# A change to a kernel

A Trainium2 kernel in raw Bass. Each change is traced through the code before it is run; then its result is given, and at the end why.

## The inputs

From the reference program:

~~~python
kernel_name = 'mk_gnn_preln_d4_gnn_r8_c51b7b'
~~~

The reference program's inputs, by name, type and shape:

~~~text
x: float32 [12500, 64]
src: int32 [400000]
dst: int32 [400000]
edge_attr_16: float32 [400000, 16]
edge_attr_64: float32 [400000, 64]
L0_gnn_W_l: float32 [64, 64]
L0_gnn_b_l: float32 [64]
L0_gnn_W_r: float32 [64, 64]
L0_gnn_b_r: float32 [64]
L0_gnn_W_e: float32 [16, 64]
L0_gnn_att: float32 [4, 16]
L0_gnn_bias: float32 [64]
L0_gnn_gamma: float32 [64]
L0_gnn_beta: float32 [64]
L1_gnn_W1: float32 [128, 64]
L1_gnn_b1: float32 [64]
L1_gnn_W2: float32 [64, 64]
L1_gnn_b2: float32 [64]
L2_gnn_W_att1: float32 [144, 144]
L2_gnn_b_att1: float32 [144]
L2_gnn_W_att2: float32 [1, 144]
L2_gnn_b_att2: float32 [1]
L2_gnn_W_lin: float32 [64, 64]
L2_gnn_b_lin: float32 [64]
L2_gnn_W_ih: float32 [192, 64]
L2_gnn_b_ih: float32 [192]
L2_gnn_W_hh: float32 [192, 64]
L2_gnn_b_hh: float32 [192]
L3_gnn_W1: float32 [64, 128]
L3_gnn_b1: float32 [128]
L3_gnn_ln_g: float32 [128]
L3_gnn_ln_b: float32 [128]
L3_gnn_W2: float32 [128, 64]
L3_gnn_b2: float32 [64]
L3_gnn_eps: float32 [1]
~~~

## The kernel

This version passes the check below. Parts that the changes do not touch are left out, as marked.

~~~python
from contextlib import ExitStack, contextmanager
import numpy as np
import concourse.bass as bass
from concourse import mybir
F32 = mybir.dt.float32
BF16 = mybir.dt.bfloat16
I32 = mybir.dt.int32
I16 = mybir.dt.int16
ALU = mybir.AluOpType
ACT = mybir.ActivationFunctionType
AX = mybir.AxisListType
P = 128
D = 64
DE = 16
T = 4
GE = T * P
SLOTS = 4
ATT = 2 * D + DE
# ... lines 19 to 22 left out
CB = 25
# ... lines 24 to 27 left out
LOW = 2.0 ** 99
# ... lines 29 to 31 left out
HEADS = 4
def at_least(eng, sem, value):
    if not isinstance(value, int) or value > 0:
        eng.wait_ge(sem, value)
def steps(eng, n, body, unroll=SLOTS, end=0, fill=None, filled=0):
# ... lines 37 to 53 left out
def before(g, k, r, by=1):
    return (g - by, (k - by) % SLOTS, r if k >= by else r - 1)
def after(g, k, r, unroll=SLOTS):
    return (g + 1, (k + 1) % unroll, r if k < unroll - 1 else r + 1)
def stage(f, lag, n, g, k, r, unroll=SLOTS):
    if not isinstance(g, int) or 0 <= g - lag < n:
        f(g - lag, (k - lag) % unroll, r + (k - lag) // unroll)
def pipeline(eng, n, body, late, unroll=SLOTS, fill=None, filled=0):
    steps(eng, n, body, unroll, end=1, fill=fill, filled=filled)
    for g in range(n, n + late):
        body(g, g % unroll, g // unroll)
# ... lines 65 to 74 left out
    def body(*at):
        for f, lag in stages:
            stage(f, lag, n, *at, unroll=2)
# ... lines 78 to 94 left out
    def body(j, u, i):
        for f, lag in stages:
            if not isinstance(j, int) or 0 <= j - lag < n:
                f(j - lag, (u - lag) % 2, i + (u - lag) // 2)
# ... lines 99 to 111 left out
def settle(eng):
    eng.nop(nofuse=True)
# ... lines 114 to 118 left out
ROWS = {}
for _name, _n in (("att", D), ("bias", D), ("gamma", D), ("beta", D), ("b2_l1", D), ("w_att2", ATT), ("b_att2", 1),
                  ("ln_g", 2 * D), ("ln_b", 2 * D), ("b2_l3", D), ("eps", 1)):
    ROWS[_name] = slice(ROWS["_end"] if ROWS else 0, (ROWS["_end"] if ROWS else 0) + _n)
    ROWS["_end"] = ROWS[_name].stop
def program(nc, x, src, dst, ea16, ea64, rowvec, wtab0, w_e, wtab1, w2, wtab2, watt_e, wgru, bgru, w1, w3, out):
    N, E = x.shape[0], src.shape[0]
    NBLK = -(-N // P)
    NB = NBLK + NBLK % 2
    assert E % (P * SORT_T) == 0 and NB < P and D == x.shape[1]
    NG = (E + NBLK * (GE - 1)) // GE
    NG = -(-NG // AHEAD) * AHEAD
    NT = (E + NBLK * (P - 1)) // P
    NT = -(-NT // (SLOTS * T)) * (SLOTS * T)
    EPP = E // P
    last_rows = N - P * (NBLK - 1)
    with ExitStack() as top:
        def dram(name, shape, dt=F32):
            return nc.dram_tensor(name, shape, dt).ap()
        def sb_in(ctx, name, shape, dt=F32):
            return ctx.enter_context(nc.sbuf_tensor(name, shape, dt))
        def ps_in(ctx, name, shape, dt=F32):
            return ctx.enter_context(nc.psum_tensor(name, shape, dt))
        held = []
        def sem_in(ctx, name):
            held.append(nc.alloc_semaphore(name))
            return held[-1]
# ... lines 146 to 172 left out
        identb = sb("identb", [P, P], BF16)
        iota_b = sb("iota_b", [P, P], BF16)
        pcol = sb("pcol", [P, 1])
        X = sb("X", [P, NB, D])
        H = sb("H", [P, NB, D])
        hw = H[:].rearrange("p b d -> p (b d)")
        blk = sb("blk", [P, NG], I32)
        rows = sb("rows", [P, ROWS["_end"]])
# ... lines 181 to 243 left out
        with phase() as ctx:
# ... lines 245 to 324 left out
            with nc.Block() as block:
# ... lines 326 to 389 left out
                def _(dve):
# ... lines 391 to 445 left out
                    for b in range(NB):
                        dve.wait_ge(s_pc[b % PIECES], 16 * (b // PIECES + 1))
                        at_least(dve, s_pu, b - 1)
                        dve.tensor_scalar(mask[:, b % 2, 0:SUB], piece[:, b % PIECES, :], node_id[:, b:b + 1], None, ALU.is_lt, ALU.add,
                                          accum_out=below_in[:, b:b + 1]).then_inc(s_pu, 1)
# ... lines 451 to 538 left out
                    lo, hi_, at0, ok, ok2, here, there = (cb[:, k:k + 1] for k in range(7))
# ... lines 540 to 598 left out
        ACC = sb("ACC", [P, NB + 1, HEADS * (D // HEADS + 1)])
        accw = ACC[:].rearrange("p b c -> p (b c)")
        Ein = lent(0, 2 * CB * D, F32).rearrange("p (k c d) -> p k c d", k=2, c=CB)
        G = lent(2 * CB * D, 3 * CB * D, F32).rearrange("p (k c d) -> p k c d", k=3, c=CB)
# ... lines 603 to 616 left out
        def in_place_of_h(ctx, *buffers):
# ... lines 618 to 661 left out
        def node_rows(layer, weights, gathered, kept, fold=False):
            NP = NB // 2
            with phase() as ctx:
# ... lines 665 to 674 left out
                with nc.Block() as block:
# ... lines 676 to 696 left out
                    def _(dve):
# ... lines 698 to 701 left out
                        def copy(j, k, r):
                            at_least(dve, s_t, j - 1)
                            settle(dve)
                            dve.tensor_copy(hb[:, k], H[:, bass.ds(j * 2, 2), :]).then_inc(s_hb, 1)
                        in_pairs(dve, NP, (copy, 0))
                    @block.tensor
                    def _(pe):
# ... lines 709 to 711 left out
                        def turn(j, k, r):
                            pe.wait_ge(s_hb, j + 1)
                            at_least(pe, s_hT, j - 1)
                            settle(pe)
                            for c in range(2):
                                mm = pe.transpose(ps_t[0:D, k, c * P:(c + 1) * P], hb[:, k, c, :], ident[:])
                            mm.then_inc(s_t, 1)
# ... lines 719 to 786 left out
        def target_attention():
            C = D // HEADS
            VC = C + 1
            F = HEADS * VC
            with phase() as ctx:
# ... lines 792 to 795 left out
                mo = sb_in(ctx, "t_mo", [P, 2, CB, HEADS])
# ... lines 797 to 806 left out
                ps_z = ps_in(ctx, "t_ps_z", [P, 5, 512])
# ... lines 808 to 821 left out
                att = rows[:, ROWS["att"]]
                def by_head(v, q):
                    return v[q].rearrange("p (h k c) -> p h k c", h=HEADS, k=VC)
                with nc.Block() as block:
# ... lines 826 to 849 left out
                        def body(*at):
                            stage(sources, -1, NCB, *at, unroll=COLS_U)
                            stage(loads, 0, NCB, *at, unroll=COLS_U)
                            stage(lambda *a: fill.load(sp, *a), 0, NCB, *at, unroll=COLS_U)
                            stage(stores, 2, NCB, *at, unroll=COLS_U)
# ... lines 855 to 862 left out
                        def body(g, k, r):
                            gathers(pool, G, tab0, idx, s_i, s_V, s_g, fill, g, k, r)
# ... lines 865 to 867 left out
                    def _(dve):
# ... lines 869 to 903 left out
                        def maxima(g, k, r):
# ... lines 905 to 934 left out
                        def body(*at):
                            stage(scores, 0, NCB, *at, unroll=COLS_U)
                            stage(maxima, 0, NCB, *at, unroll=COLS_U)
                            stage(spread, -1, NCB, *at, unroll=COLS_U)
                            stage(sums, 0, NCB, *at, unroll=COLS_U)
# ... lines 940 to 942 left out
                    def _(pe):
                        pe.wait_ge(s_w, 16 * 5)
                        def turn(g, k, r):
                            pe.wait_ge(s_a[k % 2], used(k, r, 2) * 16)
                            at_least(pe, s_eaT, g)
                            settle(pe)
                            for t in range(5):
                                mm = pe.transpose(ps_t[0:5 * DE, t * P:(t + 1) * P], eab[:, k % 2, t * 5:(t + 1) * 5, :], ident[:])
                            mm.then_inc(s_t, 1)
# ... lines 952 to 957 left out
                        def body(*at):
                            stage(turn, 0, NCB, *at, unroll=COLS_U)
                            stage(feature_rows, 0, NCB, *at, unroll=COLS_U)
                        by_columns(pe, NCB, body, 0)
                    @block.scalar
                    def _(act):
# ... lines 964 to 975 left out
                        def features(g, k, r):
                            act.wait_ge(s_t, g + 1)
                            at_least(act, s_z, g)
                            act.copy(eaT[:], ps_t[0:5 * DE, 0:5 * P]).then_inc(s_eaT, 1)
                        def weights(g, k, r):
                            act.wait_ge(s_dl, g + 1)
                            act.activation(by_head(V, k % 2)[:, :, C, 1:CW], dl[:], ACT.Exp).then_inc(s_p, 1)
                        def rescale(g, k, r):
# ... lines 984 to 994 left out
                        def body(*at):
                            stage(node_part, -1, NCB, *at, unroll=COLS_U)
                            stage(flags, -1, NCB, *at, unroll=COLS_U)
                            stage(features, -1, NCB, *at, unroll=COLS_U)
                            stage(weights, 0, NCB, *at, unroll=COLS_U)
                            stage(rescale, 0, NCB, *at, unroll=COLS_U)
                            stage(turned, 0, NCB, *at, unroll=COLS_U)
                            stage(lambda *a: fill.keys(act, *a), -2, NCB, *at, unroll=COLS_U)
# ... lines 1003 to 1083 left out
        def target_maximum():
# ... lines 1085 to 1087 left out
            with phase() as ctx:
# ... lines 1089 to 1099 left out
                ps_m = ps_in(ctx, "m_ps_m", [P, 2048])
# ... lines 1101 to 1110 left out
                with nc.Block() as block:
# ... lines 1112 to 1130 left out
                        def body(*at):
                            stage(sources, -1, NCB, *at, unroll=COLS_U)
                            stage(loads, 0, NCB, *at, unroll=COLS_U)
                            stage(lambda *a: fill.load(sp, *a), 0, NCB, *at, unroll=COLS_U)
                            stage(stores, 2, NCB, *at, unroll=COLS_U)
# ... lines 1136 to 1143 left out
                        def body(g, k, r):
                            gathers(pool, G, tab1, idx, s_i, s_z, s_g, fill, g, k, r)
# ... lines 1146 to 1178 left out
                        def body(*at):
                            stage(add, 0, NCB, *at, unroll=COLS_U)
                            stage(scan, 1, NCB, *at, unroll=COLS_U)
                            stage(spread, -1, NCB, *at, unroll=COLS_U)
# ... lines 1183 to 1185 left out
                    def _(pe):
                        pe.wait_ge(s_w, 32)
                        def turn(g, k, r, j):
                            at_least(pe, s_zT, g * NR2 + (j - 1))
                            settle(pe)
                            for i, pair in enumerate(rounds[j]):
                                n = 2 if 2 * pair + 1 < CB else 1
                                mm = pe.transpose(ps_t[0:n * D, j % 2, i * P:(i + 1) * P], zr[k % 2][:, 2 * pair:2 * pair + n, :], ident[:])
                            mm.then_inc(s_t, 1)
# ... lines 1195 to 1213 left out
                    def _(act):
                        def node_part(g, k, r):
# ... lines 1216 to 1219 left out
                            act.copy(Xv[q].rearrange("p (d c) -> p c d", c=CW)[:, 1:CW, :], Ein[:, q]).then_inc(s_xv, 1)
                        def flags(g, k, r):
# ... lines 1222 to 1225 left out
                            act.copy(Fl[q].rearrange("p (d c) -> p d c", c=CW)[:, :, 1:CW], bcast(flp[:, q], 1, D)).then_inc(s_F, 1)
# ... lines 1227 to 1231 left out
                        def copies(g, k, r):
                            for j in range(NR2):
# ... lines 1234 to 1237 left out
                                act.copy(zT[:, j % 2, 0:n], ps_t[:, j % 2, 0:n]).then_inc(s_zT, 1)
                        def messages(g, k, r):
# ... lines 1240 to 1243 left out
                            act.copy(Mv[q].rearrange("p (d c) -> p c d", c=CW)[:, 1:CW, :], ps_m[:, 0:CB * D].rearrange("p (c d) -> p c d", c=CB)).then_inc(s_mv, 1)
                        def turned(g, k, r):
# ... lines 1246 to 1249 left out
                            act.copy(So[:, q], Mv[q].rearrange("p (d c) -> p c d", c=CW)[:, 1:CW, :]).then_inc(s_So, 1)
# ... lines 1251 to 1258 left out
                        act.wait_ge(s_set, 4)
# ... lines 1260 to 1308 left out
        def node_tables(layer, weights, width, n_gather, table, fold=False):
# ... lines 1310 to 1312 left out
            with phase() as ctx:
# ... lines 1314 to 1324 left out
                with nc.Block() as block:
                    @block.sync
                    def _(sp):
                        sp.dma_start(w[:], weights).then_inc(s_w, 16)
# ... lines 1329 to 1339 left out
                    def _(dve):
                        dve.memset(hT[D:D + 1], 1.0).then_inc(s_one, 1)
                        if fold:
                            dve.wait_ge(s_w, 16)
                            dve.tensor_tensor(w[0:D, D:2 * D], w[0:D, D:2 * D], w[0:D, 0:D], ALU.subtract).then_inc(s_fold, 1)
                        def copy(j, k, r):
                            at_least(dve, s_t, j - 1)
                            settle(dve)
                            dve.tensor_copy(hb[:, k], H[:, bass.ds(j * 2, 2), :]).then_inc(s_hb, 1)
                        def keep(j, k, r):
# ... lines 1350 to 1352 left out
                            made = ps_w[:, k, :, n_gather:width]
# ... lines 1354 to 1357 left out
                            dve.tensor_tensor(rest[:], made, part[0], ALU.subtract).then_inc(s_r, 1)
# ... lines 1359 to 1363 left out
                            dve.tensor_tensor(part[2], rest[:], part[1], ALU.subtract).then_inc(s_pt, 1)
                        in_pairs(dve, NP, (copy, -2), (keep, 0))
                    @block.tensor
                    def _(pe):
# ... lines 1368 to 1370 left out
                        def turn(j, k, r):
                            pe.wait_ge(s_hb, j + 1)
                            at_least(pe, s_hT, j - 1)
                            settle(pe)
                            for c in range(2):
                                mm = pe.transpose(ps_t[0:D, k, c * P:(c + 1) * P], hb[:, k, c, :], ident[:])
                            mm.then_inc(s_t, 1)
                        def rows_of(j, k, r):
# ... lines 1379 to 1382 left out
                            for c in range(2):
                                mm = pe.matmul(ps_w[:, k, c, 0:width], hT[:, k, c, :], w[:], start=True, stop=True)
                            mm.then_inc(s_mm, 1)
                        in_pairs(pe, NP, (turn, -1), (rows_of, 0))
                    @block.scalar
                    def _(act):
                        def turned(j, k, r):
                            act.wait_ge(s_t, j + 1)
                            at_least(act, s_mm, j - 1)
                            act.copy(hT[0:D, k], ps_t[0:D, k, 0:2 * P].rearrange("d (c p) -> d c p", c=2)).then_inc(s_hT, 1)
                        def stage_rows(j, k, r):
                            act.wait_ge(s_mm, j + 1)
                            at_least(act, s_out[k], r * 16)
                            act.copy(staged[:, k], ps_w[:, k, :, 0:n_gather]).then_inc(s_st, 1)
# ... lines 1397 to 1400 left out
        def source_attention():
            U = AHEAD
            width, VC = ATT, D + 1
            GW = VC + DE
            PT = PT2
            att = rows[:, ROWS["w_att2"]]
            tpb = T // 2
            with phase() as ctx:
                def sbl(name, shape, dt=F32):
                    return sb_in(ctx, f"a_{name}", shape, dt)
# ... lines 1411 to 1417 stand in the diff
                ohN = sbl("ohN", [P, SLOTS, GE], BF16)
# ... lines 1419 to 1447 stand in the diff
                s_g = [sem_in(ctx, f"a_gathered{k}") for k in range(U)]
                def uses(k, r, slots=SLOTS):
                    return r * (U // slots) + (k // slots + 1)
                with nc.Block() as block:
                    @block.sync
                    def _(sp):
                        sp.wait_ge(s_wz, 1)
                        sp.dma_start(w[0:D, :], wtab2[0:D, 0:ATT]).then_inc(s_w, 16)
                        sp.dma_start(w[VC:GW, :], watt_e).then_inc(s_w, 16)
                        def edges(g, k, r):
# ... lines 1458 to 1462 left out
                            sp.dma_start(rs[:, k], rec[bass.ds(g * GE, GE), :].rearrange("(p t) c -> p t c", p=P)).then_inc(s_ld[k], 16)
                        def keys_out(g, k, r):
                            sp.wait_ge(s_lo, g + 1)
                            settle(sp)
                            sp.dma_start(keyc[bass.ds(g * GE, GE)].rearrange("(p t) -> p t", p=P), lo16[:, k]).then_inc(s_out[k], 16)
                        def keys_in(g, k, r):
# ... lines 1469 to 1471 left out
                            settle(sp)
                            sp.dma_start(row[:, k % 2], keyc[bass.ds(g * GE, GE)].partition_broadcast(P)).then_inc(s_row[k % 2], 16)
                        def body(*at):
                            stage(edges, 0, NG, *at, unroll=U)
                            stage(keys_out, 1, NG, *at, unroll=U)
                            stage(keys_in, 2, NG, *at, unroll=U)
# ... lines 1478 to 1484 stand in the diff
                            settle(pool)
                            for t in range(T):
                                pool.indirect_dma_start(G[:, k, t, 0:D], None, tab3,
                                                        bass.IndirectOffsetOnAxis(ap=rs[:, k, t, 1:2], axis=0)).then_inc(s_g[k], 16)
                        steps(pool, NG, body, unroll=U)
# ... lines 1490 to 1498 stand in the diff
                            at_least(dve, s_pen, g - SLOTS + 1)
# ... lines 1500 to 1563 stand in the diff
                        def turn(g, k, r):
                            pe.wait_ge(s_eac, g + 1)
                            pe.wait_ge(s_g[k], (r + 1) * (16 * T))
                            at_least(pe, s_gT, g)
                            settle(pe)
                            for t in range(T):
                                mm = pe.transpose(ps_t[0:GW, t * P:(t + 1) * P], G[:, k, t, :], ident[:])
# ... lines 1571 to 1622 stand in the diff
                            act.wait_ge(s_ld[k], (r + 1) * 16)
                            at_least(act, s_oh, g - U + 1)
                            settle(act)
                            act.copy(lo[:, k], rs[:, k, :, 0])
                            at_least(act, s_out[k], r * 16)
                            settle(act)
                            act.copy(lo16[:, k], rs[:, k, :, 0]).then_inc(s_lo, 1)
                        def features(g, k, r):
                            at_least(act, s_t, g - U + 1)
                            act.copy(G[:, k, :, VC:GW], ea_in[:, k]).then_inc(s_eac, 1)
                        def turned(g, k, r):
                            act.wait_ge(s_t, g + 1)
                            at_least(act, s_z, g - 1)
                            act.copy(gT[:, k % 2], ps_t[0:GW, :]).then_inc(s_gT, 1)
                        def penalty(g, k, r):
                            act.wait_ge(s_ohN, g + 1)
# ... lines 1639 to 1686 stand in the diff
                tab = lent(0, 2 * NT, I32).rearrange("p (o n) -> p o n", o=2)
                rs = sb_in(ctx, "g_rs", [P, SLOTS, T, REC], I32)
                ea = rs[:].bitcast(F32)[:, :, :, EA64:EA64 + D]
                G = sb_in(ctx, "g_G", [P, SLOTS, T, D])
                lo = sb_in(ctx, "g_lo", [P, T])
                oh = sb_in(ctx, "g_oh", [P, 2, T, P])
                z = sb_in(ctx, "g_z", [P, 2, T, D])
                zr = sb_in(ctx, "g_zr", [P, 2, T, D])
                ps_a = ps_in(ctx, "g_ps_a", [P, 2, T, P])
                ps_e = ps_in(ctx, "g_ps_e", [P, 2, 512])
                s_tab, s_lo, s_oh, s_e, s_z, s_zr, s_acc, s_done = (sem_in(ctx, "g_" + n) for n in (
                    "tables", "local_key", "onehot", "features_moved", "rows_added", "messages", "tile_sums", "tile_done"))
                s_ld = [sem_in(ctx, f"g_edges_landed{k}") for k in range(SLOTS)]
                s_g = [sem_in(ctx, f"g_gathered{k}") for k in range(SLOTS)]
                with nc.Block() as block:
                    @block.sync
                    def _(sp):
# ... lines 1704 to 1706 left out
                        def body(g, k, r):
                            at_least(sp, s_e, g - SLOTS + 1)
                            at_least(sp, s_lo, g - SLOTS + 1)
# ... lines 1710 to 1712 left out
                            for t in range(T // 2):
                                e = sp.value_load(tab[0:1, 1, bass.ds(g * T + t, 1)], min_val=0, max_val=(NG * T - 1) * P)
# ... lines 1715 to 1717 left out
                    def _(pool):
                        def body(g, k, r):
                            at_least(pool, s_z, g - SLOTS + 1)
                            pool.wait_ge(s_ld[k], (r + 1) * (16 * T))
                            settle(pool)
                            for t in range(T):
                                pool.indirect_dma_start(G[:, k, t, :], None, tab3,
                                                        bass.IndirectOffsetOnAxis(ap=rs[:, k, t, 1:2], axis=0)).then_inc(s_g[k], 16)
                        steps(pool, NGT, body)
                    @block.vector
                    def _(dve):
                        dve.wait_ge(s_tab, 32)
                        def group(g, k, r):
                            q = k % 2
                            dve.wait_ge(s_ld[k], (r + 1) * (16 * T))
                            at_least(dve, s_oh, g)
                            dve.tensor_copy(lo[:], rs[:, k, :, 0]).then_inc(s_lo, 1)
                            dve.wait_ge(s_lo, g + 1)
                            at_least(dve, s_acc, g - 1)
                            for t in range(T):
                                ins = dve.tensor_scalar(oh[:, q, t, :], iota_b[:], lo[:, t:t + 1], None, ALU.is_equal)
                            ins.then_inc(s_oh, 1)
# ... lines 1740 to 1742 left out
                            dve.tensor_tensor(z[:, q], ps_e[:, q, 0:T * D].rearrange("p (t d) -> p t d", t=T), G[:, k], ALU.add).then_inc(s_z, 1)
                        def keep(g, k, r):
                            for t in range(T):
                                blk_t = dve.value_load(tab[0:1, 0, bass.ds(g * T + t, 1)], min_val=0, max_val=NB)
                                acc = ACC[:, bass.ds(blk_t, 1), 0:D].rearrange("p a c -> p (a c)")
                                if t == 0:
                                    dve.wait_ge(s_acc, g + 1)
                                at_least(dve, s_done, g * T + t)
                                dve.tensor_tensor(acc, acc, ps_a[:, k % 2, t, 0:D], ALU.add).then_inc(s_done, 1)
                        def body(g, k, r):
                            group(g, k, r)
                            if not (isinstance(g, int) and g == 0):
                                keep(g - 1, (k - 1) % SLOTS, r if k else r - 1)
                        steps(dve, NGT, body)
                        keep(NGT - 1, SLOTS - 1, NGT // SLOTS - 1)
                    @block.scalar
                    def _(act):
                        act.wait_ge(s_tab, 32)
                        def upper_half(g, k, r):
                            at_least(act, s_e, g - SLOTS + 1)
# ... lines 1763 to 1769 left out
                        def features(g, k, r):
                            act.wait_ge(s_ld[k], (r + 1) * (16 * T))
                            at_least(act, s_z, g - 1)
                            settle(act)
                            act.copy(ps_e[:, k % 2, 0:T * D].rearrange("p (t d) -> p t d", t=T), ea[:, k]).then_inc(s_e, 1)
# ... lines 1775 to 1778 left out
                        def body(*at):
                            stage(features, -1, NGT, *at)
                            stage(relu, 0, NGT, *at)
                            stage(upper_half, -3, NGT, *at)
# ... lines 1783 to 1787 left out
                    def _(pe):
                        def body(g, k, r):
                            q = k % 2
                            pe.wait_ge(s_oh, g + 1)
# ... lines 1792 to 1795 left out
                            mm.then_inc(s_acc, 1)
                        steps(pe, NGT, body)
        def finish_gat():
            with phase() as ctx:
# ... lines 1800 to 1802 left out
                junk = sb_in(ctx, "b_junk", [P, P])
                epsc = sb_in(ctx, "b_eps", [P, 1])
                ps = ps_in(ctx, "b_ps", [P, 2, 512])
                s_v, s_sum, s_tot, s_std0, s_std, s_pre, s_gelu = (sem_in(ctx, "b_" + n) for n in (
# ... lines 1807 to 1809 left out
                acc = ACC[:, 0:NB, :].rearrange("p b (h c) -> p b h c", h=HEADS)
                C = D // HEADS
                with nc.Block() as block:
                    @block.vector
                    def _(dve):
# ... lines 1815 to 1822 left out
                        do(dve.tensor_tensor(O, O, bcast(rows[:, ROWS["bias"]], 1, NB), ALU.add))
# ... lines 1824 to 1826 left out
                        dve.tensor_reduce(small[:, 0], O.rearrange("p b d -> p d b"), AX.X, ALU.add).then_inc(s_sum, 1)
# ... lines 1828 to 1834 left out
                        dve.tensor_reduce(small[:, 2], Q.rearrange("p b d -> p d b"), AX.X, ALU.add).then_inc(s_sum, 1)
# ... lines 1836 to 1846 left out
                    def _(pe):
                        for i in range(2):
                            pe.wait_ge(s_sum, i + 1)
                            pe.matmul(ps[:, i, 0:D], ones[:], small[:, 2 * i], start=True, stop=True).then_inc(s_tot, 1)
                    @block.scalar
                    def _(act):
                        act.wait_ge(s_std0, 1)
                        act.activation(small[:, 0], small[:, 3], ACT.Sqrt, bias=epsc[:]).then_inc(s_std, 1)
                        act.wait_ge(s_pre, 1)
                        act.activation(Q, O, ACT.Gelu).then_inc(s_gelu, 1)
        def finish_gru():
            with phase() as ctx:
                w = sb_in(ctx, "r_w", [P, 5 * D])
                bias = sb_in(ctx, "r_bias", [2, 5 * D])
# ... lines 1861 to 1882 left out
                with nc.Block() as block:
# ... lines 1884 to 1898 left out
                    def _(dve):
# ... lines 1900 to 1926 left out
                        def copy(j, k, r):
                            at_least(dve, s_t, j - 1)
                            settle(dve)
                            dve.tensor_copy(hm[:, k, :, 0:D], at(H, j)).then_inc(s_cp, 1)
                            dve.tensor_copy(hm[:, k, :, D:2 * D], at(ACC, j)).then_inc(s_cp, 1)
# ... lines 1932 to 1937 left out
                        def blend(j, k, r):
# ... lines 1939 to 1950 left out
                            for c in range(2):
                                b = j * 2 + c
                                ins = dve.scalar_tensor_tensor(d[:, c], d[:, c], rd[:, 1, bass.ds(b, 1)], H[:, bass.ds(b, 1), :].rearrange("p a d -> p (a d)"),
# ... lines 1954 to 1960 left out
                    def _(pe):
# ... lines 1962 to 1967 left out
                        def turn(j, k, r):
                            pe.wait_ge(s_cp, j * 2 + 2)
                            at_least(pe, s_hmT, j - 1)
                            settle(pe)
                            for c in range(2):
                                mm = pe.transpose(ps_t[:, k, c * P:(c + 1) * P], hm[:, k, c, :], ident[:])
                            mm.then_inc(s_t, 1)
# ... lines 1975 to 1997 left out
        def finish_gine():
            DD = 2 * D
            with phase() as ctx:
# ... lines 2001 to 2015 left out
                with nc.Block() as block:
# ... lines 2017 to 2025 left out
                    def _(dve):
# ... lines 2027 to 2035 left out
                        def keep(j, k, r):
                            dve.wait_ge(s_mm, j + 1)
                            settle(dve)
                            dve.tensor_copy(room[:, bass.ds(j * 2, 2), 0:DD], ps_w[:, k]).then_inc(s_y, 1)
# ... lines 2040 to 2149 left out
def laid_out(i):
# ... lines 2151 to 2154 left out
    w1, att, hh = f("L1_gnn_W1"), f("L2_gnn_W_att1").T, f("L2_gnn_W_hh").T
# ... lines 2156 to 2189 left out
~~~

## The check

Each version is built for the chip and then run in the instruction-level simulator with its race detector on. The run must end, and the outputs must be finite and agree with the reference within bounds. A version can fail by a data race, a semaphore race, a deadlock, NaN or inf, wrong values, a read of memory that it has not written, or a refusal by the build. The simulator fills memory that was never written with NaN and refuses most reads of bytes that still belong to an earlier tile.

## Change 1, to the kernel above

~~~diff
--- before.py
+++ after.py
@@ -1411,7 +1411,12 @@
                 w = sbl("w_in", [GW, width])
                 rs = sbl("rs", [P, U, T, REC], I32)
                 ea_in = rs[:].bitcast(F32)[:, :, :, EA16:EA16 + DE]
-                G, oh = in_place_of_h(ctx, ("a_G", U, GW), ("a_oh", SLOTS, P))
+                taken = T * (U * GW + SLOTS * P)
+                assert taken + NG <= NB * D
+                G = hw[:, 0:T * U * GW].rearrange("p (k t c) -> p k t c", k=U, t=T)
+                oh = hw[:, T * U * GW:taken].rearrange("p (k t c) -> p k t c", k=SLOTS, t=T)
+                same = hw[:, taken:taken + NG]
+                less = sbl("less", [P, NG])
                 lo = sbl("lo", [P, U, T])
                 lo16 = sbl("lo16", [P, U, T], BF16)
                 row = sbl("row", [P, 2, GE], BF16)
@@ -1419,29 +1424,28 @@
                 pen = sbl("pen", [P, 2, GE], BF16)
                 gT = sbl("gT", [GW, 2, GE])
                 z = sbl("z", [P, T, width], BF16)
-                ss = sbl("ss", [P, T])
-                lg = sbl("lg", [P, T])
-                hi = sbl("hi", [P, T], BF16)
+                ss = sbl("ss", [P, 2, T])
+                lg = sbl("lg", [P, SLOTS, T])
+                hi = sbl("hi", [P, 2, T], BF16)
                 junk = sbl("junk", [P, GE], BF16)
-                mn = sbl("mn", [P, 1], BF16)
+                mn = sbl("mn", [P, 2], BF16)
                 mo = sbl("mo", [P, 2])
                 corr = sbl("corr", [P, SLOTS])
-                dd = sbl("dd", [P, T])
-                p = sbl("p", [P, T])
-                M = sbl("M", [P, NB + 1])
+                dd = sbl("dd", [P, 2, T])
+                p = sbl("p", [P, 2, T])
                 ps_t = ps_in(ctx, "a_ps_t", [P, GE])
-                ps_z = ps_in(ctx, "a_ps_z", [P, 2, 512])
+                ps_z = ps_in(ctx, "a_ps_z", [P, 2, 2, 512])
                 ps_lb = ps_in(ctx, "a_ps_lb", [P, GE])
                 ps_m = ps_in(ctx, "a_ps_m", [P, 512])
-                ps_a = ps_in(ctx, "a_ps_a", [P, 2, 512])
-                zv = [ps_z[:, b, 0:tpb * width].rearrange("p (t c) -> p t c", t=tpb) for b in range(2)]
+                ps_a = ps_in(ctx, "a_ps_a", [P, 512])
+                zv = [[ps_z[:, q, b, 0:tpb * width].rearrange("p (t c) -> p t c", t=tpb) for b in range(2)] for q in range(2)]
                 lbv = ps_lb[:].rearrange("n (p t) -> n t p", t=T)
                 (s_w, s_wz, s_set, s_lo, s_eac, s_t, s_gT, s_ohN, s_pen, s_z, s_sum, s_hi, s_lg, s_lb, s_mn,
-                 s_mo, s_mb, s_corr, s_me, s_d0, s_d, s_p, s_oh, s_acc, s_done) = (sem_in(ctx, "a_" + n) for n in (
+                 s_mo, s_corr, s_me, s_d0, s_d, s_p, s_oh, s_acc, s_done, s_same) = (sem_in(ctx, "a_" + n) for n in (
                     "weights", "weights_zero", "maxima_and_ones_set", "local_keys", "ea_together", "inputs_turned", "inputs_ready", "onehot_nodes",
                     "penalty", "edge_rows", "score_sums", "score_high", "score", "scores_spread",
-                    "new_max", "old_max", "max_stored", "rescale", "edge_max", "score_less_max", "exponent", "weight", "onehot_weighted",
-                    "group_sums", "group_done"))
+                    "new_max", "old_max", "rescale", "edge_max", "score_less_max", "exponent", "weight", "onehot_weighted",
+                    "group_sums", "group_done", "same_block"))
                 s_ld = [sem_in(ctx, f"a_edges_landed{k}") for k in range(U)]
                 s_out = [sem_in(ctx, f"a_keys_stored{k}") for k in range(U)]
                 s_row = [sem_in(ctx, f"a_keys_spread{k}") for k in range(2)]
@@ -1478,7 +1482,7 @@
                         pipeline(sp, NG, body, 2, unroll=U)
                     @block.gpsimd
                     def _(pool):
-                        pool.wait_ge(s_set, 2)
+                        pool.wait_ge(s_set, 3)
                         def body(g, k, r):
                             pool.wait_ge(s_ld[k], (r + 1) * 16)
                             at_least(pool, s_acc, g - U + 1)
@@ -1490,9 +1494,13 @@
                     @block.vector
                     def _(dve):
                         dve.memset(w[:], 0.0).then_inc(s_wz, 1)
-                        dve.memset(M[:], -LOW).then_inc(s_set, 1)
+                        dve.memset(mo[:], -LOW).then_inc(s_set, 1)
                         dve.memset(G[:, :, :, D:VC], 1.0).then_inc(s_set, 1)
-                        dve.wait_ge(s_set, 2)
+                        dve.memset(same[:, 0:1], 0.0).then_inc(s_set, 1)
+                        dve.tensor_tensor(same[:, 1:NG], blk[:, 1:NG], blk[:, 0:NG - 1], ALU.is_equal).then_inc(s_same, 1)
+                        dve.wait_ge(s_set, 3)
+                        dve.wait_ge(s_same, 1)
+                        dve.tensor_scalar(less[:], same, LOW, -LOW, ALU.mult, ALU.add).then_inc(s_same, 1)
                         def onehots(g, k, r):
                             dve.wait_ge(s_row[k % 2], uses(k, r, 2) * 16)
                             at_least(dve, s_me, g - SLOTS + 1)
@@ -1500,64 +1508,60 @@
                             settle(dve)
                             dve.tensor_scalar(ohN[:, k % SLOTS], row[:, k % 2], pcol[:], None, ALU.is_equal).then_inc(s_ohN, 1)
                         def scores(g, k, r):
+                            q = k % 2
                             dve.wait_ge(s_z, g + 1)
                             at_least(dve, s_sum, g * 2)
-                            at_least(dve, s_lg, g)
-                            at_least(dve, s_hi, g)
+                            at_least(dve, s_lg, g - 1)
+                            at_least(dve, s_hi, g - 1)
                             settle(dve)
                             for t in range(T):
-                                ins = dve.scalar_tensor_tensor(z[:, t, :], zv[t // tpb][:, t % tpb, :], 0.0, att, ALU.max, ALU.mult, accum_out=ss[:, t:t + 1])
+                                ins = dve.scalar_tensor_tensor(z[:, t, :], zv[q][t // tpb][:, t % tpb, :], 0.0, att, ALU.max, ALU.mult,
+                                                               accum_out=ss[:, q, t:t + 1])
                                 if t % tpb == tpb - 1:
                                     ins.then_inc(s_sum, 1)
                         def weighted(g, k, r):
                             dve.wait_ge(s_p, g + 1)
                             at_least(dve, s_acc, g - SLOTS + 1)
                             for t in range(T):
-                                ins = dve.tensor_scalar(oh[:, k % SLOTS, t, :], iota_b[:], lo[:, k, t:t + 1], p[:, t:t + 1], ALU.is_equal, ALU.mult)
+                                ins = dve.tensor_scalar(oh[:, k % SLOTS, t, :], iota_b[:], lo[:, k, t:t + 1], p[:, k % 2, t:t + 1], ALU.is_equal, ALU.mult)
                             ins.then_inc(s_oh, 1)
-                        def block_of(g):
-                            return dve.value_load(blk[0:1, bass.ds(g, 1)], min_val=0, max_val=NB)
-                        def maxima(g, k, r, b):
+                        def maxima(g, k, r):
+                            q = k % 2
                             dve.wait_ge(s_lb, g + 1)
                             dve.wait_ge(s_pen, g + 1)
                             dve.wait_ge(s_mo, g + 1)
-                            at_least(dve, s_mb, g)
-                            at_least(dve, s_me, g)
+                            at_least(dve, s_me, g - 1)
+                            at_least(dve, s_corr, g - 1)
+                            at_least(dve, s_mn, g)
                             settle(dve)
-                            dve.tensor_tensor_reduce(junk[:], ps_lb[:], pen[:, k % 2], 1.0, mo[:, k % 2:k % 2 + 1], ALU.add, ALU.max, mn[:]).then_inc(s_mn, 1)
+                            dve.tensor_tensor_reduce(junk[:], ps_lb[:], pen[:, q], 1.0, mo[:, q:q + 1], ALU.add, ALU.max, mn[:, q:q + 1]).then_inc(s_mn, 1)
                         def exponents(g, k, r):
+                            q = k % 2
                             dve.wait_ge(s_me, g + 1)
                             dve.wait_ge(s_lg, g + 1)
-                            at_least(dve, s_p, g)
+                            at_least(dve, s_p, g - 1)
                             settle(dve)
-                            dve.tensor_tensor(dd[:], lg[:], ps_m[:, 0:T], ALU.subtract).then_inc(s_d0, 1)
+                            dve.tensor_tensor(dd[:, q], lg[:, k % SLOTS], ps_m[:, 0:T], ALU.subtract).then_inc(s_d0, 1)
                             dve.wait_ge(s_d0, g + 1)
-                            dve.tensor_scalar(dd[:], dd[:], 70.0, None, ALU.min).then_inc(s_d, 1)
-                        def keep(g, k, r, b):
+                            dve.tensor_scalar(dd[:, q], dd[:, q], 70.0, None, ALU.min).then_inc(s_d, 1)
+                        def keep(g, k, r):
+                            b = dve.value_load(blk[0:1, bass.ds(g, 1)], min_val=0, max_val=NB)
                             acc = ACC[:, bass.ds(b, 1), 0:VC].rearrange("p a c -> p (a c)")
                             dve.wait_ge(s_corr, g + 1)
                             dve.wait_ge(s_acc, g + 1)
                             at_least(dve, s_done, g)
                             settle(dve)
-                            dve.scalar_tensor_tensor(acc, acc, corr[:, k % SLOTS:k % SLOTS + 1], ps_a[:, k % 2, 0:VC], ALU.mult, ALU.add).then_inc(s_done, 1)
-                        blocks = [None] * U
-                        def body(g, k, r):
-                            at = (g, k, r)
+                            dve.scalar_tensor_tensor(acc, acc, corr[:, k % SLOTS:k % SLOTS + 1], ps_a[:, 0:VC], ALU.mult, ALU.add).then_inc(s_done, 1)
+                        def body(*at):
                             stage(scores, 0, NG, *at, unroll=U)
-                            stage(weighted, 1, NG, *at, unroll=U)
+                            stage(maxima, 1, NG, *at, unroll=U)
+                            stage(exponents, 2, NG, *at, unroll=U)
+                            stage(keep, 4, NG, *at, unroll=U)
                             stage(onehots, -2, NG, *at, unroll=U)
-                            older = None
-                            if not isinstance(g, int) or g >= 2:
-                                older = blocks[k - 2] if k >= 2 else block_of(g - 2)
-                            if not isinstance(g, int) or g < NG:
-                                blocks[k] = block_of(g)
-                                maxima(g, k, r, blocks[k])
-                            if older is not None:
-                                keep(g - 2, (k - 2) % U, r + (k - 2) // U, older)
-                            stage(exponents, 0, NG, *at, unroll=U)
+                            stage(weighted, 2, NG, *at, unroll=U)
                         onehots(0, 0, 0)
                         onehots(1, 1, 0)
-                        pipeline(dve, NG, body, 2, unroll=U)
+                        pipeline(dve, NG, body, 4, unroll=U)
                     @block.tensor
                     def _(pe):
                         pe.wait_ge(s_w, 32)
@@ -1571,52 +1575,54 @@
                             mm.then_inc(s_t, 1)
                         def feature_rows(g, k, r):
                             pe.wait_ge(s_gT, g + 1)
-                            for b in range(2):
-                                at_least(pe, s_sum, g * 2 - 1 + b)
-                                for t in range(b * tpb, (b + 1) * tpb):
-                                    pe.matmul(zv[b][:, t % tpb, :], gT[:, k % 2, t * P:(t + 1) * P], w[:], start=(t % tpb == 0), stop=False)
+                            at_least(pe, s_sum, (g - 1) * 2)
+                            settle(pe)
+                            for t in range(T):
+                                pe.matmul(zv[k % 2][t // tpb][:, t % tpb, :], gT[:, k % 2, t * P:(t + 1) * P], w[:], start=(t % tpb == 0), stop=False)
                         def key_rows(g, k, r):
                             blk_g = pe.value_load(blk[0:1, bass.ds(g, 1)], min_val=0, max_val=NB)
                             pe.wait_ge(s_ohN, g + 1)
                             for t in range(T):
                                 for i in range(3):
-                                    mm = pe.matmul(zv[t // tpb][:, t % tpb, :], ohN[:, k % SLOTS].rearrange("n (p t) -> n t p", t=T)[:, t, :],
+                                    mm = pe.matmul(zv[k % 2][t // tpb][:, t % tpb, :], ohN[:, k % SLOTS].rearrange("n (p t) -> n t p", t=T)[:, t, :],
                                                    PT[:, bass.ds(blk_g, 1), i, 0:width].rearrange("p a c -> p (a c)"),
                                                    start=False, stop=(i == 2 and t % tpb == tpb - 1))
                             mm.then_inc(s_z, 1)
                         def spread(g, k, r):
                             pe.wait_ge(s_hi, g + 1)
                             at_least(pe, s_mn, g)
+                            settle(pe)
                             for t in range(T):
-                                mm = pe.matmul(lbv[:, t, :], hi[:, t:t + 1].broadcast_to([P, P]), identb[:], start=True, stop=True)
+                                mm = pe.matmul(lbv[:, t, :], hi[:, k % 2, t:t + 1].broadcast_to([P, P]), identb[:], start=True, stop=True)
                             mm.then_inc(s_lb, 1)
                         def edge_maxima(g, k, r):
                             pe.wait_ge(s_mn, g + 1)
                             at_least(pe, s_d0, g)
+                            settle(pe)
                             for t in range(T):
-                                mm = pe.matmul(ps_m[:, t:t + 1], ohN[:, k % SLOTS].rearrange("n (p t) -> n t p", t=T)[:, t, :], mn[:],
+                                mm = pe.matmul(ps_m[:, t:t + 1], ohN[:, k % SLOTS].rearrange("n (p t) -> n t p", t=T)[:, t, :], mn[:, k % 2:k % 2 + 1],
                                                start=True, stop=True)
                             mm.then_inc(s_me, 1)
                         def node_sums(g, k, r):
                             pe.wait_ge(s_oh, g + 1)
-                            at_least(pe, s_done, g - 1)
+                            at_least(pe, s_done, g)
+                            settle(pe)
                             for t in range(T):
-                                mm = pe.matmul(ps_a[:, k % 2, 0:VC], oh[:, k % SLOTS, t, :], G[:, k, t, 0:VC],
+                                mm = pe.matmul(ps_a[:, 0:VC], oh[:, k % SLOTS, t, :], G[:, k, t, 0:VC],
                                                start=(t == 0), stop=(t == T - 1))
                             mm.then_inc(s_acc, 1)
                         def body(*at):
                             stage(feature_rows, -1, NG, *at, unroll=U)
                             stage(spread, 0, NG, *at, unroll=U)
+                            stage(edge_maxima, 1, NG, *at, unroll=U)
                             stage(key_rows, -1, NG, *at, unroll=U)
-                            stage(edge_maxima, 0, NG, *at, unroll=U)
-                            stage(node_sums, 1, NG, *at, unroll=U)
-                            stage(turn, -3, NG, *at, unroll=U)
+                            stage(node_sums, 3, NG, *at, unroll=U)
+                            stage(turn, -2, NG, *at, unroll=U)
                         turn(0, 0, 0)
+                        turn(1, 1, 0)
                         feature_rows(0, 0, 0)
                         key_rows(0, 0, 0)
-                        turn(1, 1, 0)
-                        turn(2, 2, 0)
-                        pipeline(pe, NG, body, 1, unroll=U)
+                        pipeline(pe, NG, body, 3, unroll=U)
                     @block.scalar
                     def _(act):
                         def local_keys(g, k, r):
@@ -1639,48 +1645,43 @@
                             at_least(act, s_mn, g - 1)
                             act.activation(pen[:, k % 2], ohN[:, k % SLOTS], ACT.Copy, bias=-LOW, scale=LOW).then_inc(s_pen, 1)
                         def high_part(g, k, r):
+                            q = k % 2
                             act.wait_ge(s_sum, g * 2 + 2)
-                            at_least(act, s_lb, g)
-                            act.activation(hi[:], ss[:], ACT.Identity, bias=rows[:, ROWS["b_att2"]]).then_inc(s_hi, 1)
-                            at_least(act, s_d0, g)
-                            act.activation(lg[:], ss[:], ACT.Identity, bias=rows[:, ROWS["b_att2"]]).then_inc(s_lg, 1)
+                            at_least(act, s_lb, g - 1)
+                            act.activation(hi[:, q], ss[:, q], ACT.Identity, bias=rows[:, ROWS["b_att2"]]).then_inc(s_hi, 1)
+                            at_least(act, s_d0, g - SLOTS + 1)
+                            act.activation(lg[:, k % SLOTS], ss[:, q], ACT.Identity, bias=rows[:, ROWS["b_att2"]]).then_inc(s_lg, 1)
                         def rescale(g, k, r):
+                            q = k % 2
                             act.wait_ge(s_mn, g + 1)
                             at_least(act, s_done, g - SLOTS + 1)
                             settle(act)
-                            act.activation(corr[:, k % SLOTS:k % SLOTS + 1], mn[:], ACT.Exp, bias=mo[:, k % 2:k % 2 + 1], scale=-1.0).then_inc(s_corr, 1)
-                            act.copy(M[:, bass.ds(block_of(g), 1)], mn[:]).then_inc(s_mb, 1)
+                            act.activation(corr[:, k % SLOTS:k % SLOTS + 1], mn[:, q:q + 1], ACT.Exp, bias=mo[:, q:q + 1], scale=-1.0).then_inc(s_corr, 1)
                             if not is_group(g, NG - 1):
-                                act.wait_ge(s_mb, g + 1)
-                                old_maximum(*after(g, k, r, U))
-                        def block_of(g):
-                            return act.value_load(blk[0:1, bass.ds(g, 1)], min_val=0, max_val=NB)
-                        def old_maximum(g, k, r):
-                            at_least(act, s_corr, g - 1)
-                            act.copy(mo[:, k % 2:k % 2 + 1], M[:, bass.ds(block_of(g), 1)]).then_inc(s_mo, 1)
+                                at_least(act, s_corr, g)
+                                act.activation(mo[:, 1 - q:2 - q], mn[:, q:q + 1], ACT.Identity, bias=less[:, bass.ds(g + 1, 1)],
+                                               scale=same[:, bass.ds(g + 1, 1)]).then_inc(s_mo, 1)
                         def weights(g, k, r):
                             act.wait_ge(s_d, g + 1)
-                            at_least(act, s_oh, g)
-                            act.activation(p[:], dd[:], ACT.Exp).then_inc(s_p, 1)
+                            at_least(act, s_oh, g - 1)
+                            act.activation(p[:, k % 2], dd[:, k % 2], ACT.Exp).then_inc(s_p, 1)
                         def body(*at):
                             stage(high_part, 0, NG, *at, unroll=U)
+                            stage(rescale, 1, NG, *at, unroll=U)
+                            stage(weights, 2, NG, *at, unroll=U)
                             stage(turned, -2, NG, *at, unroll=U)
+                            stage(penalty, 0, NG, *at, unroll=U)
                             stage(local_keys, -5, NG, *at, unroll=U)
                             stage(features, -5, NG, *at, unroll=U)
-                            stage(penalty, -1, NG, *at, unroll=U)
-                            stage(rescale, 0, NG, *at, unroll=U)
-                            stage(weights, 0, NG, *at, unroll=U)
-                        act.wait_ge(s_set, 2)
-                        old_maximum(0, 0, 0)
+                        act.wait_ge(s_set, 3)
+                        act.wait_ge(s_same, 2)
+                        act.copy(mo[:, 0:1], mo[:, 0:1]).then_inc(s_mo, 1)
                         for g in range(5):
                             local_keys(g, g, 0)
-                            if g < 4:
-                                features(g, g, 0)
+                            features(g, g, 0)
                         for g in range(2):
                             turned(g, g, 0)
-                        penalty(0, 0, 0)
-                        features(4, 4, 0)
-                        pipeline(act, NG, body, 0, unroll=U)
+                        pipeline(act, NG, body, 2, unroll=U)
         def segment_sum():
             NGT = NT // T
             with phase() as ctx:
~~~

### Trace

1. The diff, hunk by hunk.
- 1411: `G`, `oh` and new `same` [P, NG] are cut from `hw`; new SBUF `less`.
- 1419: `ss`, `hi`, `mn`, `dd`, `p` get 2 slots, `lg` 4; `M` goes; `ps_z` becomes [P,2,2,512], `ps_a` [P,512]; `s_mb` out, `s_same` in.
- 1478: pool waits `s_set` 3.
- 1490: memsets of `mo`, `same[:, 0:1]`; `same` and `less` computed.
- 1500: DVE slots, relaxed waits, lags 0, 1, 2, 4, -2, 2.
- 1571: PE slots, lags -1, 0, 1, -1, 3, -2; new prologue order.
- 1639: ACT slots; next `mo` built from `mn`, `same`, `less`; new lags and prologue.

2. PSUM: `ps_t` 1, `ps_z` 4, `ps_lb` 1, `ps_m` 1, `ps_a` 1 make 8 banks, which is the limit. The new assert needs `U`, `NB` and `NG`; their values are not printed.

3. Do the prologues and first trips finish? `steps` is left out; `stage` gives index g minus lag.
- PE `turn(1)` needs `s_gT` 1 from `turned(0)`, which needs `s_t` 1 from `turn(0)`; ACT issues `features(0..4)` before it.
- `key_rows(0)` needs `onehots(0)`, in the DVE prologue.
- Trip 0. DVE `scores(0)` needs `s_z` 1. ACT `high_part(0)` needs `s_sum` 2. PE runs `feature_rows(1)`, `spread(0)`, `key_rows(1)`, `turn(2)`. ACT `turned(2)` needs `s_t` 3 and `s_z` 1, and gets both.
- Trip 1. DVE `maxima(0)` needs `s_lb` 1, `s_pen` 1 (`penalty(0)`, ACT trip 0) and `s_mo` 1. PE `spread(1)` needs `s_mn` 1. `rescale(0)` follows `high_part(1)`.
- Middle trip n. `exponents(n-2)` needs `edge_maxima(n-2)` from PE trip n-1. `edge_maxima(n-1)` needs `s_d0` n-1 from `exponents(n-2)` in DVE trip n, before `keep`. `keep(n-4)` needs `node_sums(n-4)`, PE trip n-1. `node_sums(n-3)` needs `s_done` n-3 from that `keep`. `onehots(n+2)` needs `s_me` n-1 and `s_pen` n-1, both from trip n-1. `weighted(n-2)` needs `weights(n-2)`, ACT trip n, and `s_acc` n-5.
- `local_keys(g)` in ACT trip g-5 needs `s_oh` g-U+1, from DVE trip g-U+2. `U` must be a multiple of 4 for the `k % SLOTS` slots. With U=8 that is trip g-6, one trip earlier.
- The pool gather of group g needs `node_sums(g-8)`, PE trip g-5; `turn(g)` sits in PE trip g-2.
- The tails of 4, 3 and 2 equal the largest lags. No cycle appears for U=8. The waits in `edges` and `keys_in` are left out.

4. Is `same[:, 0:1]` or `less` read early? DVE waits `s_set` 3 and `s_same` 1 before it writes `less`; ACT waits `s_set` 3 and `s_same` 2. The ACT self-copy of `mo[:, 0:1]` follows the memset through `s_set`. `same` lies at `hw[:, taken:]`, clear of `G` and `oh`. `is_equal` takes int32 inputs from partition 0 and writes fp32; block numbers are below 128 and exact.

5. Slot reuse on the score path.
- `zv[q]`: `feature_rows(g)` waits `s_sum` (g-1)*2, the end of `scores(g-2)`.
- `ss[:, q]`: `scores(g)` waits `s_lg` and `s_hi` g-1, which is `high_part(g-2)`.
- `hi[:, q]`: `s_lb` g-1 covers `spread(g-2)`.
- `lg` with 4 slots: `s_d0` g-3 covers `exponents(g-4)`.
- `dd[:, q]`: `s_p` g-1. `p`: `s_oh` g-1.
- `ps_lb`: `spread(g)` waits `s_mn` g. `ps_m`: `s_d0` g. `ps_a`, now one bank: `s_done` g puts `keep(g-1)` before `node_sums(g)`.
- `gT[:, k % 2]`: `turned(g)` waits `s_z` g-1, incremented by the last matmul of `key_rows(g-2)`. The Trainium skill, "TensorE: Matmul & The Clock Gate", states that matmuls finish in program order, so `feature_rows(g-2)` is done.

6. Slot reuse on the maximum path.
- `mn[:, q]` is written by `maxima(g)`. `edge_maxima(g-2)` is covered by `s_me` g-1 and the `corr` read by `s_corr` g-1. The second read in `rescale(g-2)` increments `s_mo` to g, and `maxima(g)` waits g+1.
- `mo[:, 1-q]` is written in `rescale(g)` for group g+1. Its old readers are `maxima(g-1)`, covered by `s_mn` g+1, and the `corr` activation of g-1, covered by `at_least(act, s_corr, g)`.
- `corr(g)` reads `mo[:, q]`, written on ACT in `rescale(g-1)`. That write raised `s_mo` to g+1, `maxima(g)` waited on it, and `rescale(g)` waits `s_mn` g+1. The chain orders it.
- At g=0 the write of `mo[:, 1]` follows the memset by `s_set`.

7. Dynamic operands. `rescale` passes `bias=less[:, bass.ds(g + 1, 1)]` and `scale=same[:, bass.ds(g + 1, 1)]`. The last group is skipped by `is_group`, so the index stays below NG. A register-held offset on ACT pointer operands arises if `g` is not an int; the Trainium skill does not say whether the build accepts it. DVE already takes `rd[:, 1, bass.ds(b, 1)]` as a pointer scalar, which does not settle it for ACT. This stays open.

8. Values of `mo`. `less = same*LOW - LOW` is 0 in the same block and -2^99 in a new one. So the next `mo` is `mn` or -2^99, as `M` gave, provided groups of one block are consecutive in `blk`; the sort is left out.

9. The rescale factor. The line is `activation(corr, mn, Exp, bias=mo, scale=-1.0)`, so exp(mo - mn). `mn` is a maximum seeded with `mo`, so mn ≥ mo before the bf16 rounding, and `mo` is -2^99 or a former bf16 value, both exact. The exponent is at most 0. For a node with no edge in a new block, `pen` is -2^99, score plus `pen` rounds to -2^99, and corr is exp(0) = 1. With mn = -2^99 and same = 0, the next `mo` is -0 - 2^99, finite. For a block seen earlier and met again, the reset gives corr 0 or 1, still finite. No NaN arises here.

10. PSUM flags. In each `zv` bank `start` is set only at `t % tpb == 0`. Between `feature_rows(g+1)` and `key_rows(g+1)` come `spread` and `edge_maxima`, whose `start=True` clears bits only in their own banks. `node_sums` opens with `start=(t == 0)`. DVE reads `zv[q]` while PE writes `zv[1-q]`, two other banks. The accumulations are intact.

11. `pen[:, k % 2]`: `penalty(g)` waits `s_mn` g-1, which is `maxima(g-2)` in DVE trip g-1. `lo[:, k]` is guarded by `s_oh` g-U+1. `rs[:, k]` reuse rests on the unprinted waits of `edges`. `G[:, k, :, VC:GW]` is read only by `turn`, covered by `s_t` g-U+1. `junk` is ordered by `at_least(dve, s_mn, g)`.

12. No certain fault shows in the printed lines. The riskiest new access is the ACT write of `mo[:, 1 - q:2 - q]`, closed by `act.wait_ge(s_mn, g + 1)` and `at_least(act, s_corr, g)`. The open risks are a build refusal of the dynamic `scale` and `bias` or of the assert, then a race or deadlock through the unprinted waits. The version is expected to pass.

Verdict before the run: it passes the check (chance of passing: 66 in 100).

### Result

The version passed the check. It also gave the right result on a Trainium2 chip.

## Why change 1 passed

A near version failed with a data race:

~~~text
PsumBankConflict: PSUM bank conflict (core 0): PE WRITE(a_ps_s) and the earlier DVE READ(a_ps_s) both use PSUM bank 7, partitions 0-31, and nothing orders them: the earlier instruction is DVE instruction #3701 and engine PE is only synchronized with DVE instructions through #3700.
Prior Instruction I-19421 : DVE TensorTensor out=[dt.float32@a_dd_set:[[8, 128], [1, 4]]] in=[dt.float32@a_lg_set:[[16, 128], [1, 4]], dt.float32@a_ps_s_set+256:[[512, 128], [1, 4]]] op=AluOpType.subtract  update:S[a_score_less_max]++1
[cut]
~~~

From that version to this one (the hunks that bear on the fault; 2 others are left out):

~~~diff
--- before.py
+++ after.py
@@ -1436,10 +1436,9 @@
                 ps_t = ps_in(ctx, "a_ps_t", [P, GE])
                 ps_z = ps_in(ctx, "a_ps_z", [P, 2, 2, 512])
-                ps_lb = ps_in(ctx, "a_ps_lb", [P, 2, GE])
-                ps_s = ps_in(ctx, "a_ps_s", [P, 512])
-                ps_a = [ps_s[:, q * P:q * P + VC] for q in range(2)]
-                ps_m = [ps_s[:, (2 + q) * P:(2 + q) * P + T] for q in range(2)]
+                ps_lb = ps_in(ctx, "a_ps_lb", [P, GE])
+                ps_m = ps_in(ctx, "a_ps_m", [P, 512])
+                ps_a = ps_in(ctx, "a_ps_a", [P, 512])
                 zv = [[ps_z[:, q, b, 0:tpb * width].rearrange("p (t c) -> p t c", t=tpb) for b in range(2)] for q in range(2)]
-                lbv = [ps_lb[:, q].rearrange("n (p t) -> n t p", t=T) for q in range(2)]
+                lbv = ps_lb[:].rearrange("n (p t) -> n t p", t=T)
                 (s_w, s_wz, s_set, s_lo, s_eac, s_t, s_gT, s_ohN, s_pen, s_z, s_sum, s_hi, s_lg, s_lb, s_mn,
                  s_mo, s_corr, s_me, s_d0, s_d, s_p, s_oh, s_acc, s_done, s_same) = (sem_in(ctx, "a_" + n) for n in (
@@ -1543,5 +1542,5 @@
                             at_least(dve, s_p, g - 1)
                             settle(dve)
-                            dve.tensor_tensor(dd[:, q], lg[:, k % SLOTS], ps_m[q], ALU.subtract).then_inc(s_d0, 1)
+                            dve.tensor_tensor(dd[:, q], lg[:, k % SLOTS], ps_m[:, 0:T], ALU.subtract).then_inc(s_d0, 1)
                             dve.wait_ge(s_d0, g + 1)
                             dve.tensor_scalar(dd[:, q], dd[:, q], 70.0, None, ALU.min).then_inc(s_d, 1)
@@ -1553,11 +1552,11 @@
                             at_least(dve, s_done, g)
                             settle(dve)
-                            dve.scalar_tensor_tensor(acc, acc, corr[:, k % SLOTS:k % SLOTS + 1], ps_a[k % 2], ALU.mult, ALU.add).then_inc(s_done, 1)
+                            dve.scalar_tensor_tensor(acc, acc, corr[:, k % SLOTS:k % SLOTS + 1], ps_a[:, 0:VC], ALU.mult, ALU.add).then_inc(s_done, 1)
                         def body(*at):
                             stage(scores, 0, NG, *at, unroll=U)
                             stage(maxima, 1, NG, *at, unroll=U)
                             stage(exponents, 2, NG, *at, unroll=U)
+                            stage(keep, 4, NG, *at, unroll=U)
                             stage(onehots, -2, NG, *at, unroll=U)
-                            stage(keep, 4, NG, *at, unroll=U)
                             stage(weighted, 2, NG, *at, unroll=U)
                         onehots(0, 0, 0)
@@ -1592,23 +1591,23 @@
                         def spread(g, k, r):
                             pe.wait_ge(s_hi, g + 1)
-                            at_least(pe, s_mn, g - 1)
+                            at_least(pe, s_mn, g)
                             settle(pe)
                             for t in range(T):
-                                mm = pe.matmul(lbv[k % 2][:, t, :], hi[:, k % 2, t:t + 1].broadcast_to([P, P]), identb[:], start=True, stop=True)
+                                mm = pe.matmul(lbv[:, t, :], hi[:, k % 2, t:t + 1].broadcast_to([P, P]), identb[:], start=True, stop=True)
                             mm.then_inc(s_lb, 1)
                         def edge_maxima(g, k, r):
                             pe.wait_ge(s_mn, g + 1)
-                            at_least(pe, s_d0, g - 1)
+                            at_least(pe, s_d0, g)
                             settle(pe)
                             for t in range(T):
-                                mm = pe.matmul(ps_m[k % 2][:, t:t + 1], ohN[:, k % SLOTS].rearrange("n (p t) -> n t p", t=T)[:, t, :], mn[:, k % 2:k % 2 + 1],
+                                mm = pe.matmul(ps_m[:, t:t + 1], ohN[:, k % SLOTS].rearrange("n (p t) -> n t p", t=T)[:, t, :], mn[:, k % 2:k % 2 + 1],
                                                start=True, stop=True)
                             mm.then_inc(s_me, 1)
                         def node_sums(g, k, r):
                             pe.wait_ge(s_oh, g + 1)
-                            at_least(pe, s_done, g - 1)
+                            at_least(pe, s_done, g)
                             settle(pe)
                             for t in range(T):
-                                mm = pe.matmul(ps_a[k % 2], oh[:, k % SLOTS, t, :], G[:, k, t, 0:VC],
+                                mm = pe.matmul(ps_a[:, 0:VC], oh[:, k % SLOTS, t, :], G[:, k, t, 0:VC],
                                                start=(t == 0), stop=(t == T - 1))
                             mm.then_inc(s_acc, 1)
~~~

The weakest place was PSUM. Doubling `ps_z` to four banks leaves four banks for `ps_t`, `ps_lb`, `ps_m` and `ps_a`. The near version doubled `ps_lb` too and packed two `ps_m` slots and two `ps_a` slots into the single bank `a_ps_s`.

The message names the DVE subtract that updates `a_score_less_max`. That is the read of `ps_m[q]` in `exponents`, and a PE write to the same bank 7 was not ordered behind it. The message is cut before the PE instruction. It is likely a matmul of `edge_maxima`, whose `at_least(pe, s_d0, g - 1)` frees the slot of group g-2 but not the read of group g-1 in the other columns. A matmul of `node_sums` is also possible.

The rule stands in the message and in the Trainium skill, "PSUM — Partial Sum Buffer": two engines collide on one bank and quadrant even at disjoint columns, so the guard goes by bank. No chip result is shown for the near version.

Here `ps_m = ps_in(ctx, "a_ps_m", [P, 512])` and `ps_a` each own a bank with one slot. `at_least(pe, s_d0, g)` puts the subtract of group g-1 before `edge_maxima(g)`. `at_least(pe, s_done, g)` does the same for `keep(g-1)` and `node_sums(g)`, and `at_least(pe, s_mn, g)` for `maxima(g-1)` and `spread(g)`.

The trace in hindsight. Steps 2 and 5 decided it: 1+4+1+1+1 = 8 banks, with `s_mn` g, `s_d0` g and `s_done` g guarding `ps_lb`, `ps_m` and `ps_a`. Step 3 holds one false detail: `s_pen` n-1, which `onehots(n+2)` waits for, comes from `penalty(n-2)` in ACT trip n-2 (lag 0), not from trip n-1. The wait is met a trip earlier, so the conclusion stands. Step 12 named the `mo` write as riskiest; the near version broke on the PSUM banks instead. The result settles the open doubts: the build accepts the `scale` and `bias` operands of step 7, the assert of step 2 holds, and no deadlock arose. Step 3 assumed U=8 and rested on the left-out `steps` and the waits of `edges` and `keys_in`. Step 8 rested on the left-out sort, and step 11 on the waits of `edges`.

To carry over. When a change deepens a pipeline and reshapes PSUM tensors to fit eight banks, list which slots share a bank. Then check that each matmul is ordered after the latest DVE or ACT read of that bank and quadrant, not merely the last read of its own columns, and that each such read is ordered after the earlier matmuls into the other slots.
